# A change to a kernel

A Trainium2 kernel in raw Bass. Each change is traced through the code before it is run; then its result is given, and at the end why.

## The inputs

From the reference program:

~~~python
kernel_name = 'mk_seq_postln_d2_jaxref_r8_4bf7a7'
~~~

The reference program's inputs, by name, type and shape:

~~~text
L0_attn_x: float32 [4, 512, 128]
L0_attn_wq: float32 [1024, 128]
L0_attn_w_kv_down: float32 [64, 128]
L0_attn_w_k_up: float32 [1024, 64]
L0_attn_w_v_up: float32 [1024, 64]
L0_attn_wo: float32 [128, 1024]
L0_ffn_keys: float32 [16, 128]
L0_ffn_w1: float32 [16, 512, 128]
L0_ffn_b1: float32 [16, 512]
L0_ffn_w2: float32 [16, 128, 512]
L0_ffn_b2: float32 [16, 128]
L0_ffn_rw: float32 [16, 128]
L0_ffn_rb: float32 [16]
L1_attn_Wq: float32 [128, 128]
L1_attn_Wk: float32 [128, 128]
L1_attn_Wv: float32 [128, 128]
L1_ffn_wqkv: float32 [2, 128, 1536]
L1_ffn_q_scale: float32 [2, 64]
L1_ffn_k_scale: float32 [2, 64]
L1_ffn_wo: float32 [2, 512, 128]
L1_ffn_ln_g: float32 [2, 128]
L1_ffn_ln_b: float32 [2, 128]
L1_ffn_w1: float32 [2, 128, 682]
L1_ffn_b1: float32 [2, 682]
L1_ffn_w2: float32 [2, 341, 128]
L1_ffn_b2: float32 [2, 128]
~~~

## The kernel

This version passes the check below. Parts that the changes do not touch are left out, as marked.

~~~python
from contextlib import ExitStack
import numpy as np
import concourse.bass as bass
from concourse import mybir
ALU = mybir.AluOpType
ACT = mybir.ActivationFunctionType
AX = mybir.AxisListType
F32 = mybir.dt.float32
BF16 = mybir.dt.bfloat16
F32R = mybir.dt.float32r
P = 128
NB = 4
S = 512
D = 128
TPB = S // P
NT = NB * TPB
# ... lines 17 to 28 left out
QUADS = NH1 // 4
# ... lines 30 to 38 left out
class Preloaded:
    def __init__(self, nc, ctx, io):
        self.loads = []
        def tile(name, shape, dt=F32):
            return ctx.enter_context(nc.sbuf_tensor("pre_" + name, shape, dt))
        def load(dst, src):
            self.loads.append((dst, src))
        self.w1 = tile("w1", [P, 2, FF + FB])
        self.w2 = tile("w2", [P, 2, FB, D])
        self.b2 = tile("b2", [NE, D])
        self.iota = tile("iota", [P, NE])
        load(self.iota[:, :], io["iota"])
        load(self.b2[:, :], io["b2"])
        load(self.w1[:, :, :], io["w1T"][:, 0:2, :])
        load(self.w2[:, :, :, :], io["w2T"][:, 0:2 * FB, :].rearrange("p (e f) d -> p e f d", e=2))
        self.wq, self.wk = (tile(n, [P, QUADS * P]) for n in ("wq", "wk"))
        self.wv = tile("wv", [P, P])
        self.rot = tile("rot", [P, 4 * NB])
        self.identb = tile("identb", [P, P], BF16)
        for dst, src in ((self.wq, "c_wqT"), (self.wk, "c_wkT"), (self.wv, "c_wvT"), (self.rot, "c_rot"),
                         (self.identb, "identb")):
            load(dst[:, :], io[src])
        self.wqkv = [tile(f"wqkv{i}", [P, 3, INNER]) for i in range(LAYERS)]
        self.wo = [tile(f"wo{i}", [P, INNER // P, D]) for i in range(LAYERS)]
        self.base_c = tile("base_c", [P, TPB, 2, HD2])
        self.base_s = tile("base_s", [P, TPB, 2, HD2])
        self.qks = [tile(f"qks{i}", [P, 2, HD2]) for i in range(LAYERS)]
        self.wmask = tile("wmask", [P, 2, KEYS], BF16)
        load(self.base_c[:, :, :, :], io["cos1"])
        load(self.base_s[:, :, :, :], io["sin1"])
        load(self.wmask[:, :, :], io["wmask"])
        self.m_w1 = [tile(f"m_w1{i}", [P, 2, HID]) for i in range(LAYERS)]
        self.m_w2 = [tile(f"m_w2{i}", [P, HB, D]) for i in range(LAYERS)]
        self.m_b1 = [tile(f"m_b1{i}", [P, 2, HB]) for i in range(LAYERS)]
        self.m_lgb = [tile(f"m_lgb{i}", [P, 2]) for i in range(LAYERS)]
        for i in range(LAYERS):
            load(self.wqkv[i][:, :, :], io["wqkv"][i])
            load(self.wo[i][:, :, :], io["l_wo"][i])
            load(self.qks[i][:, 0, :], io["q_scale"][i:i + 1, :].broadcast_to([P, HD2]))
            load(self.qks[i][:, 1, :], io["k_scale"][i:i + 1, :].broadcast_to([P, HD2]))
            load(self.m_w1[i][:, :, :], io["l_w1"][i])
            load(self.m_b1[i][:, :, :], io["l_b1"][i])
            load(self.m_lgb[i][:, :], io["l_gb"][i])
# ... lines 82 to 94 stand in the diff
        self.rstd = sb("rstd", [P, NT])
        self.eps = sb("eps", [P, TPB])
        self.neg_half = sb("neg_half", [P, TPB])
        self.consts = sem("consts")
        self.stats_done = sem("stats_done")
        self.mv_done = sem("mv_done")
        self.var_done = sem("var_done")
        self.rstd_done = sem("rstd_done")
        self.norm_done = sem("norm_done")
        self.turn_mm = sem("turn_mm")
        self.turn_ev = sem("turn_ev")
    def pool(self, pool):
# ... lines 107 to 110 left out
        for b in range(NB):
            t = slice(b * TPB, (b + 1) * TPB)
            pool.wait_ge(self.mv_done, b + 1)
            nc.gpsimd.tensor_tensor(self.var[:, t], self.mv[:, t, 1], self.eps[:, :], ALU.add
# ... lines 115 to 118 left out
    def vector(self, dve):
        nc, x = self.nc, self.keep["x"]
        def moments(b):
            dve.wait_ge(self.ready, self.counts[b])
# ... lines 123 to 139 left out
    def tensor(self, pe):
        for b in range(NB):
            pe.wait_ge(self.norm_done, b + 1)
            for t in range(TPB):
                ins = self.nc.tensor.transpose(self.ps[:, self.banks[b], t * P:(t + 1) * P],
                                               self.keep["x"][:, b * TPB + t, :], self.keep["ident"][:, :])
            ins.then_inc(self.turn_mm, 1)
# ... lines 147 to 154 stand in the diff
def attention0(nc, ctx, io, keep):
    def sb(name, shape, dt=F32):
        return ctx.enter_context(nc.sbuf_tensor("a_" + name, shape, dt))
    def sem(name):
        return nc.alloc_semaphore("a_" + name)
    ps = keep["ps"]
    qk_ps = ps[:, 0, :]
    o_ps = ps[:, 6, :]
    m_ps = ps[:, 7, :]
# ... lines 164 to 178 left out
    qkT = sb("qkT", [P, 2, 2, S])
# ... lines 180 to 182 left out
    rden_x = sb("rden_x", [P, S])
    prob = sb("prob", [P, 4, S])
    probT = sb("probT", [P, 2, S])
    o_sb = sb("o_sb", [P, S])
    oT = sb("oT", [P, S])
# ... lines 188 to 194 left out
    x, xT, ident = keep["x"], keep["xT"], keep["ident"]
# ... lines 196 to 222 left out
    y_add = sem("y_add")
# ... lines 224 to 227 left out
    NI = NP0 * NB
    SCALE = HD0 ** -0.5
    norm = Norm(nc, ctx, keep, ps, [0, 1, 2, 3], y_add, [NI - NB + b + 1 for b in range(NB)], "an_")
    block = ctx.enter_context(nc.Block())
    def each(eng, step):
        for b in range(NB):
            step(b, b, False)
        with eng.Fori(1, NP0 - 1) as h:
            for b in range(NB):
                step(h * NB + b, b, False)
        for b in range(NB):
            step(NI - NB + b, b, b == NB - 1)
    def later(n):
        return not isinstance(n, int) or n > 0
# ... lines 242 to 246 left out
    def _(sp):
        def load(dst, src):
            sp.dma_start(dst, src).then_inc(w_ld, 16)
        def load_later(dst, src):
            sp.dma_start(dst, src).then_inc(o_ld, 16)
# ... lines 252 to 254 left out
        load(xT, io["xT"].rearrange("c (b n) -> c b n", b=NB))
# ... lines 256 to 260 left out
        load(ident[:, :], io["ident"])
# ... lines 262 to 267 left out
        for dst, src in keep["pre"].loads:
            sp.dma_start(dst, src).then_inc(pre_ld, 16)
        sp.wait_ge(pre_ld, 16 * len(keep["pre"].loads))
    @block.gpsimd
    def _(pool):
        nc.gpsimd.memset(ones[:, :], 1.0).then_inc(ones_set, 1)
        def rope_sum(n, w):
            pool.wait_ge(rope_mul, 2 * n + w + 1)
            wait_past(pool, qkT_mm, 2 * n + w - 1)
            nc.gpsimd.tensor_tensor(qk_r[:, w, :, :], qk_c[:, w, :, :], qk_s[:, w, :, :], ALU.add
                                    ).then_inc(rope_add, 1)
# ... lines 279 to 284 left out
        rope_sum(0, 0)
        rope_sum(0, 1)
        pool.wait_ge(ones_set, 1)
        def step(n, b, final):
            if not final:
                rope_sum(n + 1, 0)
            if later(n):
                widen(n - 1)
            if not final:
                rope_sum(n + 1, 1)
        each(pool, step)
        widen(NI - 1)
        norm.pool(pool)
    @block.scalar
    def _(act):
        act.wait_ge(set_mm, 1)
        nc.scalar.activation(wqk[:, :, P:2 * P], ps[:, 0:2, :].rearrange("p a (h n) -> p (a h) n", n=P),
                             ACT.Copy).then_inc(set_ev, 1)
        act.wait_ge(lat_mm, 1)
        nc.scalar.activation(lat[:, :, :], ps[:, 4:6, :].rearrange("p a (t l) -> p (a t) l", l=LAT), ACT.Copy
                             ).then_inc(lat_ev, 1)
        def copy_qkT(n, b, w):
            act.wait_ge(qkT_mm, 2 * n + w + 1)
            nc.scalar.activation(qkT[:, b % 2, w, :], qk_ps, ACT.Copy).then_inc(qkT_ev, 1)
# ... lines 309 to 316 left out
        def copy_pT(n, p):
            act.wait_ge(pT_mm, NU * n + 2 * p + 2)
            nc.scalar.activation(probT[:, 1, 0:width(p)], ps[:, 5, 0:width(p)], ACT.Copy).then_inc(pT_ev[1], 1)
        def copy_o(n):
            act.wait_ge(o_mm, n + 1)
            wait_past(act, o_norm, n)
            nc.scalar.activation(o_sb[:, :], o_ps, ACT.Copy).then_inc(o_ev, 1)
# ... lines 324 to 326 left out
        nc.scalar.activation(wvo[:, :, :], ps[:, 6:8, :].rearrange("p a (h n) -> p (a h) n", n=P),
                             ACT.Copy).then_inc(set_ev, 1)
        def step(n, b, final):
            exp(n, b, 0, 0)
            if later(n):
                copy_pT(n - 1, 3)
            exp(n, b, 0, 1)
            exp(n, b, 1, 0)
            if later(n):
                copy_o(n - 1)
            exp(n, b, 1, 1)
            copy_pT(n, 0)
            exp(n, b, 2, 0)
            exp(n, b, 2, 1)
            copy_pT(n, 1)
            if not final:
                copy_qkT(n + 1, b + 1, 0)
            exp(n, b, 3, 0)
            exp(n, b, 3, 1)
            if not final:
                copy_qkT(n + 1, b + 1, 1)
            copy_pT(n, 2)
        each(act, step)
        copy_pT(NI - 1, 3)
        copy_o(NI - 1)
        norm.scalar(act)
    @block.vector
    def _(dve):
        dve.wait_ge(w_ld, 16 * NWEIGHTS)
        nc.vector.tensor_scalar(wqk[:, :, 0:P], wqk[:, :, 0:P], SCALE, None, ALU.mult).then_inc(wq_scaled, 1)
        def rope(n, w):
            h = HD0 // 2
            src = qk_ps.rearrange("p (t g d) -> p t g d", t=TPB, d=HD0)
            dve.wait_ge(qk_mm, 2 * n + w + 1)
            wait_past(dve, rope_add, 2 * n + w - 1)
            nc.vector.tensor_tensor(qk_c[:, w, :, :].rearrange("p t (g d) -> p t g d", d=HD0), src,
                                    cos[:, :, None, :].broadcast_to([P, TPB, 2, HD0]), ALU.mult)
            for a in (0, h):
                ins = nc.vector.tensor_tensor(
                    qk_s[:, w, :, :].rearrange("p t (g d) -> p t g d", d=HD0)[:, :, :, a:a + h],
                    src[:, :, :, h - a:2 * h - a],
# ... lines 368 to 381 left out
        def normalise(n):
# ... lines 383 to 385 left out
            nc.vector.tensor_tensor(oT[:, :], m_ps, o_sb[:, :], ALU.mult).then_inc(o_norm, 1)
        def add_y(n, b):
            dve.wait_ge(y_mm, n + 1)
            wait_past(dve, y_add, n - NB + 1)
            ts = slice(b * TPB, (b + 1) * TPB)
            nc.vector.tensor_tensor(x[:, ts, :], m_ps.rearrange("p (t d) -> p t d", d=D), x[:, ts, :],
                                    ALU.add).then_inc(y_add, 1)
# ... lines 393 to 395 left out
        def step(n, b, final):
            before = (b - 1) % NB
            rowmax(n, b, 0, 0)
            rowmax(n, b, 0, 1)
            if later(n):
                copy_pT(n - 1, 3)
            if not final:
                rope(n + 1, 0)
            rowmax(n, b, 1, 0)
            rowmax(n, b, 1, 1)
            if later(n):
                reciprocal(n - 1, before)
            copy_pT(n, 0)
            if not final:
                rope(n + 1, 1)
            rowmax(n, b, 2, 0)
            rowmax(n, b, 2, 1)
            copy_pT(n, 1)
            if later(n):
                normalise(n - 1)
            rowmax(n, b, 3, 0)
            rowmax(n, b, 3, 1)
            copy_pT(n, 2)
            if later(n):
                add_y(n - 1, before)
        each(dve, step)
# ... lines 422 to 425 left out
        nc.vector.scalar_tensor_tensor(router[:, :], keysT[:, :], 2.0, rwT[:, :], ALU.mult, ALU.add).then_inc(rt1, 1)
        nc.vector.tensor_tensor(keys2[:, :], keysT[:, :], keysT[:, :], ALU.mult).then_inc(rt1, 1)
        norm.vector(dve)
# ... lines 429 to 434 left out
    def _(pe):
# ... lines 436 to 439 left out
        for n in range(NT):
            ins = nc.tensor.matmul(ps[:, 4 + n // 8, (n % 8) * LAT:(n % 8 + 1) * LAT],
                                   xT[:, n // TPB, (n % TPB) * P:(n % TPB + 1) * P], wdT[:, :], start=True, stop=True)
# ... lines 443 to 445 left out
        def project(n, b, w):
# ... lines 447 to 451 left out
            for t in range(TPB):
                ins = nc.tensor.matmul(qk_ps[:, t * P:(t + 1) * P], xT[:, b, t * P:(t + 1) * P],
                                       wqk[:, bass.ds(h, 1), w * P:(w + 1) * P].rearrange("p a n -> p (a n)"),
                                       start=True, stop=True)
            ins.then_inc(qk_mm, 1)
        def turn_qk(n, w):
            pe.wait_ge(rope_mul, 2 * n + 2)
            pe.wait_ge(rope_add, 2 * n + w + 1)
            if w:
                pe.wait_ge(qkT_ev, 2 * n + 1)
            for t in range(TPB):
                ins = nc.tensor.transpose(qk_ps[:, t * P:(t + 1) * P], qk_r[:, w, t, :], ident[:, :])
            ins.then_inc(qkT_mm, 1)
# ... lines 465 to 499 left out
        def spread(n):
            pe.wait_ge(r_wide, n + 1)
            wait_past(pe, y_add, n)
# ... lines 503 to 525 left out
        def step(n, b, final):
            scores(n, b, 0)
            if later(n):
                values(n - 1, (b - 1) % NB, 2)
                turn_p(n - 1, 3)
            if not final:
                project(n + 1, (b + 1) % NB, 0)
            scores(n, b, 1)
            if later(n):
                values(n - 1, (b - 1) % NB, 3)
            turn_p(n, 0)
            if not final:
                project(n + 1, (b + 1) % NB, 1)
            scores(n, b, 2)
            if isinstance(n, int) and n == 0:
                pe.wait_ge(set_ev, 2)
            values(n, b, 0)
            turn_p(n, 1)
            if not final:
                turn_qk(n + 1, 0)
            if later(n):
                spread(n - 1)
            scores(n, b, 3)
            values(n, b, 1)
            if not final:
                turn_qk(n + 1, 1)
            if later(n):
                output(n - 1)
            turn_p(n, 2)
# ... lines 555 to 565 left out
        for n in range(NT):
            if n % TPB == 0:
                pe.wait_ge(norm.turn_ev, n // TPB + 1)
            c = slice(n * NE, (n + 1) * NE)
            nc.tensor.matmul(ps[:, 5, c], xT[:, n // TPB, (n % TPB) * P:(n % TPB + 1) * P], router[:, :],
# ... lines 571 to 573 left out
def experts0(nc, ctx, io, keep):
    def sb(name, shape, dt=F32):
        return ctx.enter_context(nc.sbuf_tensor("m_" + name, shape, dt))
    def sem(name):
        return nc.alloc_semaphore("m_" + name)
    ps = keep["ps"]
    pre = keep["pre"]
    w1, w2, b2, iota = pre.w1, pre.w2, pre.b2, pre.iota
    w1p = sb("w1p", [P, 2, 2, FF], F32R)
    w2p = sb("w2p", [P, 2, 2, FB, D], F32R)
    xp = sb("xp", [P, 2, NB, S], F32R)
    gates_d = nc.dram_tensor("m_gates_d", (NE, NB * S), F32).ap()
    gate_all = sb("gate_all", [P, 2, NB * S])
    gated = sb("gated", [P, 2, S])
# ... lines 588 to 598 left out
    gatesT = sb("gatesT", [NE, NB * S])
    hid = sb("hid", [P, 2, FB, S])
    hidp = sb("hidp", [P, 2, 2, FB, S], F32R)
    x, xT, logits, ident = keep["x"], keep["xT"], keep["logits"], keep["ident"]
# ... lines 603 to 628 left out
    norm = Norm(nc, ctx, keep, ps, [0, 1, 2, 3], x_ev, [1, 2, 3, 4], "mn_")
    block = ctx.enter_context(nc.Block())
    @block.sync
    def _(sp):
        def spread(e, k):
            sp.dma_start(gate_all[:, k, :], gates_d[bass.ds(e, 1), :].broadcast_to([P, NB * S])).then_inc(g_ld[k], 16)
# ... lines 635 to 639 left out
        with sp.Fori(1, NE // 2) as pair:
            for k in range(2):
# ... lines 642 to 646 left out
                sp.dma_start(w1[:, k, :], io["w1T"][:, bass.ds(e, 1), :].rearrange("d a f -> d (a f)")
                             ).then_inc(w1_ld[k], 16)
                sp.dma_start(w2[:, k, :, :], io["w2T"][:, bass.ds(e * FB, FB), :]).then_inc(w2_ld[k], 16)
# ... lines 650 to 653 left out
    def _(pool):
# ... lines 655 to 671 left out
        with pool.Fori(1, NE // 2) as pair:
# ... lines 673 to 676 left out
        norm.pool(pool)
    @block.scalar
    def _(act):
        for b in range(NB):
            nc.scalar.activation(xp[:, 0, b, :], xT[:, b, :], ACT.Copy).then_inc(x_high, 1)
        act.wait_ge(x_low, NB)
        def gelus(n, c, k):
            def high(f):
                act.wait_ge(gelu_done, n * FB + f + 1)
                nc.scalar.activation(hidp[:, c % 2, 0, f, :], hid[:, c % 2, f, :], ACT.Copy).then_inc(high_done, 1)
# ... lines 687 to 697 left out
        for b in range(NB):
            act.wait_ge(gT_mm, b + 1)
            nc.scalar.activation(gatesT[:, b * S:(b + 1) * S], ps[0:NE, 4 + b, :], ACT.Copy).then_inc(gT_ev, 1)
        with act.Fori(0, NE // 2) as pair:
# ... lines 702 to 705 left out
        for b in range(NB):
            act.wait_ge(x_mm, b + 1)
            nc.scalar.activation(x[:, b * TPB:(b + 1) * TPB, :], ps[:, 4 + b, :].rearrange("p (t d) -> p t d", d=D),
                                 ACT.Copy).then_inc(x_ev, 1)
        norm.scalar(act)
    @block.vector
    def _(dve):
        for b in range(NB):
            dve.wait_ge(x_high, b + 1)
            nc.vector.tensor_tensor(xp[:, 1, b, :], xT[:, b, :], xp[:, 0, b, :], ALU.subtract
# ... lines 716 to 736 left out
        nc.vector.tensor_reduce(topz[:, :], tope[:, :, :], AX.X, ALU.add).then_inc(gate_step, 1)
# ... lines 738 to 746 left out
        nc.vector.tensor_reduce(gates[:, :, :], hitw[:, :, :, :].rearrange("p t k e -> p t e k"), AX.X, ALU.add
# ... lines 748 to 751 left out
        with dve.Fori(0, NE // 2) as pair:
            for k in range(2):
                for c in range(NB):
# ... lines 755 to 760 left out
                    nc.vector.tensor_tensor(gated[:, c % 2, :], ps[:, 4 + c % 2, :],
                                            gate_all[:, k, c * S:(c + 1) * S], ALU.mult).then_inc(mul_done, 1)
                    dve.wait_ge(mul_done, n + 3)
                    nc.vector.tensor_tensor(xT[:, c, :], xT[:, c, :], gated[:, c % 2, :], ALU.add
                                            ).then_inc(acc_done, 1)
        dve.wait_ge(acc_done, NB + STEPS)
        for b in range(NB):
            dve.wait_ge(b2_mm, b + 1)
            nc.vector.tensor_tensor(xT[:, b, :], ps[:, 4 + b, :], xT[:, b, :], ALU.add).then_inc(b2_add, 1)
        norm.vector(dve)
    @block.tensor
    def _(pe):
        passes = ((0, 0), (1, 0), (0, 1))
        def up(n, c, k):
            for f in range(FB):
                wait_past(pe, gelu_done, n * FB - FB + f + 1 if not isinstance(n, int) else 0)
# ... lines 777 to 784 left out
        for b in range(NB):
            for t in range(TPB):
                ins = nc.tensor.transpose(ps[0:NE, 4 + b, t * P:(t + 1) * P], gates[:, b * TPB + t, :], ident[:, :])
            ins.then_inc(gT_mm, 1)
        pe.wait_ge(gT_ev, NB)
        with pe.Fori(0, NE // 2) as pair:
# ... lines 791 to 809 left out
        for b in range(NB):
            nc.tensor.matmul(ps[:, 4 + b, :], b2[:, :], gatesT[:, b * S:(b + 1) * S], start=True, stop=True
                             ).then_inc(b2_mm, 1)
        for b in range(NB):
            pe.wait_ge(b2_add, b + 1)
            for t in range(TPB):
                ins = nc.tensor.transpose(ps[:, 4 + b, t * P:(t + 1) * P], xT[:, b, t * P:(t + 1) * P], ident[:, :])
            ins.then_inc(x_mm, 1)
        pe.wait_ge(gelu_done, FB * (STEPS + 1))
        norm.tensor(pe)
def attention1(nc, ctx, io, keep):
    def sb(name, shape, dt=F32):
        return ctx.enter_context(nc.sbuf_tensor("c_sb_" + name, shape, dt))
    def sem(name):
        return nc.alloc_semaphore("c_" + name)
    ps = keep["ps"]
    m_ps = ps[:, 7, :]
    o_ps = ps[:, 6, :]
    shT_ps = m_ps.bitcast(BF16)[:, 0:S]
    pre = keep["pre"]
    wq, wk, wv, rot, identb = pre.wq, pre.wk, pre.wv, pre.rot, pre.identb
    lead = sb("lead", [P, 2, S], F32R)
    st = sb("st", [P, 2, 4, S], F32R)
# ... lines 833 to 836 left out
    shT = sb("shT", [P, 2, S], BF16)
    oneb = sb("oneb", [P, P], BF16)
    pT = sb("pT", [P, 2, 4, TPB, S])
    oT = sb("oT", [P, S])
    rcp = sb("rcp", [P, TPB, 4])
    att = sb("att", [P, TPB, 4, HD1])
    x, xT, ident = keep["x"], keep["xT"], keep["ident"]
# ... lines 844 to 846 left out
    v_mm = sem("v_mm")
    v_ev = sem("v_ev")
# ... lines 849 to 864 left out
    x_add = sem("x_add")
    NQ = NB * QUADS
    NUNIT = 8
# ... lines 868 to 874 stand in the diff
    def exp_turn(e):
        return AHEAD + 2 * e if e < ALL - AHEAD else ALL + e
    def pair(turn):
# ... lines 878 to 893 left out
    def _(pool):
# ... lines 895 to 900 left out
        pool.wait_ge(v_ev, NB)
        def values_in(m):
            b, q = m // QUADS, m % QUADS
# ... lines 904 to 908 left out
        def add(m):
            b, q = m // QUADS, m % QUADS
            pool.wait_ge(att_done, m + 1)
            xs = x[:, b * TPB:(b + 1) * TPB, q * 32:(q + 1) * 32]
            nc.gpsimd.tensor_tensor(xs, xs, att[:, :, :, :].rearrange("p t g d -> p t (g d)"), ALU.add
                                    ).then_inc(x_add, 1)
        for m in range(NQ):
            values_in(m)
            if m >= 2:
                add(m - 2)
        add(NQ - 2)
        add(NQ - 1)
        norm.pool(pool)
    @block.scalar
    def _(act):
        def leading(m, w):
# ... lines 925 to 927 left out
            c = 2 * w * NB + m // QUADS
            src = o_ps if m == 0 and w == 1 else m_ps
            nc.scalar.activation(lead[:, w, :], src, ACT.Copy, scale=rot[:, c:c + 1]).then_inc(lead_ev, 1)
        def copy_v(b):
            act.wait_ge(v_mm, b + 1)
            nc.scalar.activation(v_all[:, b * TPB:(b + 1) * TPB, :].rearrange("p t d -> p (t d)"), o_ps, ACT.Copy
                                 ).then_inc(v_ev, 1)
        def copy_shift(m):
# ... lines 936 to 938 left out
            nc.scalar.activation(shT[:, m % 2, :], shT_ps, ACT.Copy).then_inc(sh_ev, 1)
# ... lines 940 to 946 left out
        def copy_o(m):
# ... lines 948 to 950 left out
            nc.scalar.activation(oT[:, :], o_ps, ACT.Copy).then_inc(oT_ev, 1)
        leading(0, 0)
        leading(0, 1)
        copy_v(0)
        leading(1, 0)
        copy_v(1)
        leading(1, 1)
        copy_v(2)
        leading(2, 0)
        copy_v(3)
# ... lines 961 to 982 left out
        norm.scalar(act)
    @block.vector
    def _(dve):
        def remain(m, w):
# ... lines 987 to 989 left out
            c = (2 * w + 1) * NB + m // QUADS
            src = o_ps if m == 0 and w == 1 else m_ps
            nc.vector.scalar_tensor_tensor(st[:, w, m % 4, :], src, rot[:, c:c + 1], lead[:, w, :],
# ... lines 993 to 1011 left out
        def normalise(m):
            dve.wait_ge(oT_mm, m + 1)
            if m:
                dve.wait_ge(x_add, m)
            o4 = m_ps.rearrange("p (t g c) -> p t g c", t=TPB, g=4)
# ... lines 1017 to 1068 left out
        norm.vector(dve)
    @block.tensor
    def _(pe):
        def project(m, w):
            b, q = m // QUADS, m % QUADS
# ... lines 1074 to 1079 left out
            nc.tensor.matmul(o_ps if m == 0 and w == 1 else m_ps, (wq, wk)[w][:, q * P:(q + 1) * P], xT[:, b, :],
                             start=True, stop=True).then_inc(qk_mm, 1)
        def project_v(b):
            if b:
                pe.wait_ge(v_ev, b)
            else:
                pe.wait_ge(st_done, 2)
            for t in range(TPB):
                ins = nc.tensor.matmul(o_ps[:, t * P:(t + 1) * P], xT[:, b, t * P:(t + 1) * P], wv[:, :],
                                       start=True, stop=True)
            ins.then_inc(v_mm, 1)
# ... lines 1091 to 1136 left out
        def turn_o(m):
# ... lines 1138 to 1142 left out
            for i in range(TPB):
                ins = nc.tensor.transpose(m_ps[:, i * P:(i + 1) * P], oT[:, i * P:(i + 1) * P], ident[:, :])
# ... lines 1145 to 1149 left out
        project_v(0)
# ... lines 1151 to 1153 left out
        project_v(1)
# ... lines 1155 to 1157 left out
        project_v(2)
# ... lines 1159 to 1161 left out
        project_v(3)
# ... lines 1163 to 1188 left out
        norm.tensor(pe)
def local_attention(nc, ctx, io, keep, layer):
# ... lines 1191 to 1194 left out
    def sb(name, shape, dt=F32):
        return ctx.enter_context(nc.sbuf_tensor(f"l{layer}_sb_" + name, shape, dt))
    def sem(name):
        return nc.alloc_semaphore(f"l{layer}_" + name)
    ps = keep["ps"]
    o_ps = ps[:, 6, :]
    m_ps = ps[:, 7, :]
    PAIRS = NH2 // 2
    tab_c = sb("tab_c", [P, TPB, 2, HD2])
    tab_s = sb("tab_s", [P, TPB, 2, HD2])
# ... lines 1205 to 1211 stand in the diff
    ssqc = sb("ssqc", [P, 2 * NH2])
    rn = sb("rn", [P, TPB, 2 * NH2])
    neg_half = sb("neg_half", [P, 2 * NH2])
# ... lines 1215 to 1225 left out
    prob = sb("prob", [P, 2, 2, 2 * P])
    probT = sb("probT", [P, 2, 2, 2 * P])
    rden_x = sb("rden_x", [P, NH2, HD2])
# ... lines 1229 to 1238 stand in the diff
    raw_done = sem("raw_done")
    sqr_done = sem("sqr_done")
    ssq_sum = sem("ssq_sum")
# ... lines 1242 to 1261 left out
    y_mm = sem("y_mm")
    y_add = sem("y_add")
    block = ctx.enter_context(nc.Block())
# ... lines 1265 to 1282 stand in the diff
        raw = qk_raw[:, :, :].rearrange("p w (g d) -> p w g d", d=HD2)
        def rope_s(n, t):
            pool.wait_ge(raw_done, n + 1)
            wait_past(pool, rope_add, n)
            for a in (0, h):
                ins = nc.gpsimd.tensor_tensor(
                    qk_s[:, :, :].rearrange("p w (g d) -> p w g d", d=HD2)[:, :, :, a:a + h],
                    raw[:, :, :, h - a:2 * h - a], tab(tab_s, t, a, a + h), ALU.mult)
            ins.then_inc(rope_mul, 1)
        def norms(n, t):
            pool.wait_ge(ssq_done, n + 1)
            nc.gpsimd.tensor_tensor(rn[:, t, NH2:2 * NH2], ssqc[:, NH2:2 * NH2], neg_half[:, 0:NH2], ALU.pow
                                    ).then_inc(rn_step, 1)
            pool.wait_ge(rope_add, n + 1)
            pool.wait_ge(rn_step, 2 * n + 1)
            wait_past(pool, qkT_mm, 2 * n)
            nc.gpsimd.tensor_tensor(k_n[:, :].rearrange("p (h d) -> p h d", d=HD2),
                                    qk_r[:, 1, :].rearrange("p (h d) -> p h d", d=HD2),
                                    rn[:, t, NH2:2 * NH2, None].broadcast_to([P, NH2, HD2]), ALU.mult
                                    ).then_inc(qk_norm, 1)
            nc.gpsimd.tensor_tensor(rn[:, t, 0:NH2], ssqc[:, 0:NH2], neg_half[:, 0:NH2], ALU.pow
                                    ).then_inc(rn_step, 1)
            pool.wait_ge(rn_step, 2 * n + 2)
# ... lines 1306 to 1309 left out
                                    ones[:, None, :].broadcast_to([P, NH2, HD2]), ALU.mult).then_inc(r_wide, 1)
        pool.wait_ge(tab_done, 3)
        rope_s(0, 0)
# ... lines 1313 to 1321 stand in the diff
        act.wait_ge(inited, 4)
        def copy_qk(n):
            act.wait_ge(qk_mm, n + 1)
            wait_past(act, rope_mul, n)
            wait_past(act, c_mul, n)
            wait_past(act, sqr_done, n)
            nc.scalar.activation(qk_raw[:, :, :], ps[:, 0:2, :], ACT.Copy).then_inc(raw_done, 1)
        def squares(n):
            act.wait_ge(raw_done, n + 1)
            wait_past(act, ssq_sum, n)
            nc.scalar.activation(sqr[:, :], qk_raw[:, :, :].rearrange("p a n -> p (a n)"), ACT.Square
                                 ).then_inc(sqr_done, 1)
        def copy_v(n, t):
            act.wait_ge(v_mm, n + 1)
            nc.scalar.activation(v[:, t, :], m_ps, ACT.Copy).then_inc(v_ev, 1)
        def copy_qT(n, t):
            act.wait_ge(qkT_mm, 2 * n + 1)
            nc.scalar.activation(qT[:, t % 2, :, :], ps[:, 0, :].rearrange("p (a n) -> p a n", n=P), ACT.Copy
                                 ).then_inc(qkT_ev, 1)
        def copy_kT(n, t):
            act.wait_ge(qkT_mm, 2 * n + 2)
            k4 = ps[:, 1, :].rearrange("p (a n) -> p a n", n=P)
            nc.scalar.activation(kT[:, t % 2, :, WIN:KEYS], k4, ACT.Copy).then_inc(qkT_ev, 1)
            nc.scalar.activation(kT[:, (t + 1) % 2, :, 0:WIN], k4[:, :, P - WIN:P], ACT.Copy).then_inc(qkT_ev, 1)
# ... lines 1346 to 1357 left out
        def copy_pT(n, t, k):
            act.wait_ge(pT_mm, PAIRS * n + k + 1)
            c = slice(0 if t else P, 2 * P)
            nc.scalar.activation(probT[:, 1, :, c], ps[:, 5, :].rearrange("p (i c) -> p i c", i=2)[:, :, c],
                                 ACT.Copy).then_inc(pT_ev[1], 1)
        def copy_o(n):
            act.wait_ge(o_mm, n + 1)
            wait_past(act, o_norm, n)
            nc.scalar.activation(o_sb[:, :], o_ps, ACT.Copy).then_inc(o_ev, 1)
        copy_qk(0)
        squares(0)
        copy_v(0, 0)
        copy_qk(1)
        copy_qT(0, 0)
        copy_kT(0, 0)
        squares(1)
        copy_v(1, 1)
# ... lines 1375 to 1405 stand in the diff
        for a in (0, h):
            nc.vector.tensor_tensor(tab_s[:, :, :, a:a + h], base_s[:, :, :, a:a + h],
                                    qks[:, None, :, h - a:2 * h - a].broadcast_to([P, TPB, 2, h]), ALU.mult
# ... lines 1409 to 1411 left out
        def rope_c(n, t):
            dve.wait_ge(raw_done, n + 1)
            wait_past(dve, rope_add, n)
            nc.vector.tensor_tensor(qk_c[:, :, :].rearrange("p w (g d) -> p w g d", d=HD2), raw,
                                    tab(tab_c, t, 0, HD2), ALU.mult).then_inc(c_mul, 1)
        def rope_sum(n):
            dve.wait_ge(rope_mul, n + 1)
            dve.wait_ge(c_mul, n + 1)
            wait_past(dve, qkT_mm, 2 * n)
            nc.vector.tensor_tensor(qk_r[:, :, :], qk_c[:, :, :], qk_s[:, :, :], ALU.add).then_inc(rope_add, 1)
        def squares(n):
            dve.wait_ge(sqr_done, n + 1)
            nc.vector.tensor_reduce(ssq[:, :], sqr[:, :].rearrange("p (g d) -> p g d", d=HD2), AX.X, ALU.add
                                    ).then_inc(ssq_sum, 1)
            dve.wait_ge(ssq_sum, n + 1)
            wait_past(dve, rn_step, 2 * n)
            nc.vector.tensor_scalar(ssqc[:, :], ssq[:, :], 1e-24, None, ALU.max).then_inc(ssq_done, 1)
# ... lines 1429 to 1446 left out
        def normalise(n):
            dve.wait_ge(r_mm, n + 1)
            dve.wait_ge(o_ev, n + 1)
            wait_past(dve, y_mm, n)
# ... lines 1451 to 1478 stand in the diff
        add_y(NT - 1)
# ... lines 1480 to 1499 stand in the diff
                ins = nc.tensor.transpose(ps[:, w, a * P:(a + 1) * P], src[:, a * P:(a + 1) * P], ident[:, :])
            ins.then_inc(qkT_mm, 1)
        def scores(n, t, m):
# ... lines 1503 to 1519 left out
        def turn_p(n, t, k):
            pe.wait_ge(exp_done, PAIRS * n + k + 1)
            wait_past(pe, pT_ev[k % 2], 2 * n + k // 2)
            for i in range(2):
                for a in range(0 if t else 1, 2):
                    ins = nc.tensor.transpose(ps[:, 4 + k % 2, (2 * i + a) * P:(2 * i + a + 1) * P],
                                              prob[:, k % 2, i, a * P:(a + 1) * P], ident[:, :])
            ins.then_inc(pT_mm, 1)
        def values(n, t, m):
            for j in range(2):
                pe.wait_ge(pT_ev[j], 2 * n + m + 1)
            if m == 0:
                wait_past(pe, o_ev, n)
                pe.wait_ge(v_ev, n + 1)
# ... lines 1534 to 1538 left out
                                               v[:, (t + a - 1) % TPB, u * HD2:(u + 1) * HD2],
                                               probT[:, j, i, a * P:(a + 1) * P], start=(a == 1),
                                               stop=(a == 0 or t == 0), skip_group_check=True)
            if m == 1:
# ... lines 1543 to 1549 stand in the diff
            ins.then_inc(r_mm, 1)
        def output(n):
            pe.wait_ge(o_norm, n + 1)
            for a in range(4):
# ... lines 1554 to 1583 stand in the diff
        output(NT - 1)
def gated_mlp(nc, ctx, io, keep, layer):
    def sb(name, shape, dt=F32):
        return ctx.enter_context(nc.sbuf_tensor(f"g{layer}_sb_" + name, shape, dt))
    def sem(name):
        return nc.alloc_semaphore(f"g{layer}_" + name)
    ps = keep["ps"]
    pre = keep["pre"]
    w1, w2, b1, lgb = pre.m_w1[layer], pre.m_w2[layer], pre.m_b1[layer], pre.m_lgb[layer]
    hT = sb("hT", [P, S])
# ... lines 1594 to 1599 left out
    hn = sb("hn", [P, TPB, D])
    hnT = sb("hnT", [P, 2, S])
    gl = sb("gl", [P, 2, S])
    hid = sb("hid", [P, 2, HB, S])
    x, xT, ident = keep["x"], keep["xT"], keep["ident"]
    inited = sem("inited")
# ... lines 1606 to 1620 left out
    y_add = sem("y_add")
    x2_mm = sem("x2_mm")
    x2_ev = sem("x2_ev")
    block = ctx.enter_context(nc.Block())
    @block.gpsimd
    def _(pool):
        nc.gpsimd.memset(eps[:, :], EPS).then_inc(inited, 1)
        nc.gpsimd.memset(neg_half[:, :], -0.5).then_inc(inited, 1)
        nc.gpsimd.memset(hT[:, 0:1], 0.0).then_inc(inited, 1)
        nc.gpsimd.memset(hid[:, :, HB - 1, :], 1.0).then_inc(inited, 1)
        pool.wait_ge(inited, 4)
        for b in range(NB):
            t = slice(b * TPB, (b + 1) * TPB)
            pool.wait_ge(mv_done, b + 1)
            nc.gpsimd.tensor_tensor(var[:, t], mv[:, t, 1], eps[:, :], ALU.add).then_inc(var_done, 1)
# ... lines 1636 to 1638 left out
    def _(act):
        act.wait_ge(inited, 4)
        def shift(b):
            act.wait_ge(x1_mm, b + 1)
            nc.scalar.activation(hT[0:64, :], ps[0:64, 0, :], ACT.Copy).then_inc(x1_ev, 1)
            nc.scalar.activation(hT[64:P, 1:S], ps[64:P, 0, 0:S - 1], ACT.Copy).then_inc(x1_ev, 1)
# ... lines 1645 to 1650 left out
        for b in range(NB):
# ... lines 1652 to 1658 left out
                    act.wait_ge(hid_done, n - 1)
                nc.scalar.activation(gl[0:r, n % 2, :], ps[0:r, 3 + n % 2, :], ACT.Gelu, bias=b1[0:r, 1, k:k + 1]
                                     ).then_inc(gelu_done, 1)
# ... lines 1662 to 1668 stand in the diff
        def moments(b):
            dve.wait_ge(h_mm, b + 1)
            for t in range(TPB):
# ... lines 1672 to 1687 left out
        for b in range(NB):
            for k in range(HB):
# ... lines 1690 to 1699 left out
                nc.vector.scalar_tensor_tensor(hid[0:r, b % 2, k, :], ps[0:r, 5 + n % 2, :], b1[0:r, 0, k:k + 1],
                                               gl[0:r, n % 2, :], ALU.add, ALU.mult).then_inc(hid_done, 1)
            dve.wait_ge(y_mm, b + 1)
            ts = slice(b * TPB, (b + 1) * TPB)
            nc.vector.tensor_tensor(x[:, ts, :], ps[:, 7, :].rearrange("p (t d) -> p t d", d=D), x[:, ts, :],
                                    ALU.add).then_inc(y_add, 1)
    @block.tensor
    def _(pe):
        def turn(bank, src, done):
            for t in range(TPB):
                ins = nc.tensor.transpose(ps[:, bank, t * P:(t + 1) * P], src(t), ident[:, :])
            ins.then_inc(done, 1)
# ... lines 1712 to 1715 left out
        def turn_h(b):
            pe.wait_ge(x1_ev, 2 * (b + 1))
            pe.wait_ge(inited, 3)
            if b:
                pe.wait_ge(hn_done, b)
            turn(1, lambda t: hT[:, t * P:(t + 1) * P], h_mm)
# ... lines 1722 to 1742 left out
        def down(b):
            pe.wait_ge(hid_done, HB * (b + 1))
            if b:
                pe.wait_ge(x2_ev, b)
# ... lines 1747 to 1755 left out
        for b in range(NB):
# ... lines 1757 to 1762 left out
            pe.wait_ge(y_add, b + 1)
            turn(7, lambda t: x[:, b * TPB + t, :], x2_mm)
def save_x(nc, ctx, keep):
    saved = nc.alloc_semaphore("x3_saved")
    block = ctx.enter_context(nc.Block())
# ... lines 1768 to 1770 left out
def finish(nc, ctx, keep, out):
    ps = keep["ps"]
    summed = nc.alloc_semaphore("f_summed")
    stored = nc.alloc_semaphore("f_stored")
    norm = Norm(nc, ctx, keep, ps, [0, 1, 2, 3], summed, [1, 2, 3, 4], "fn_")
    block = ctx.enter_context(nc.Block())
    x, x3 = keep["x"], keep["x3"]
    @block.gpsimd
    def _(pool):
        norm.pool(pool)
    @block.vector
    def _(dve):
        for b in range(NB):
            ts = slice(b * TPB, (b + 1) * TPB)
            nc.vector.tensor_tensor(x[:, ts, :], x[:, ts, :], x3[:, ts, :], ALU.add).then_inc(summed, 1)
        norm.vector(dve)
    @block.sync
    def _(sp):
        for b in range(NB):
            ts = slice(b * TPB, (b + 1) * TPB)
            sp.wait_ge(norm.norm_done, b + 1)
            sp.dma_start(out[b].rearrange("(t p) d -> p t d", p=P), x[:, ts, :]).then_inc(stored, 16)
        sp.wait_ge(stored, 16 * NB)
def program(nc, io, out):
    with ExitStack() as ctx:
        def tile(name, shape):
            return ctx.enter_context(nc.sbuf_tensor("keep_" + name, shape, F32))
        def run(phase, *args):
            with nc.cleanup_on_exit(), ExitStack() as inner:
                phase(nc, inner, *args)
# ... lines 1801 to 1808 stand in the diff
        run(save_x, keep)
        for layer in range(LAYERS):
            run(local_attention, io, keep, layer)
# ... lines 1812 to 1819 left out
def shape_constants():
# ... lines 1821 to 1823 left out
    c["ident"] = np.eye(P, dtype=f32)
# ... lines 1825 to 1827 left out
    cos, sin = rotary(S, HD0)
    first = np.where(np.arange(HD0) < HD0 // 2, -1, 1).astype(f32)
    c["cos0"], c["sin0"] = cos, sin * first
# ... lines 1831 to 1835 left out
    cos, sin = rotary(S, HD2)
    half = np.arange(0, HD2, 2, dtype=f32)
    base = (half + f32(0.4 * HD2)) / f32(1.4 * HD2)
    power = (np.arange(S, dtype=f32) - S // 2) / f32(WIN // 2)
# ... lines 1840 to 1842 left out
    c["sin1"] = np.stack([8 * sin * scale * first, sin / scale * first], 1)\
# ... lines 1844 to 1848 left out
def layouts(i):
    a = {}
    x = i["L0_attn_x"]
    a["x"] = x.reshape(NT, P, D).transpose(1, 0, 2)
    a["xT"] = x.reshape(NB * S, D).T
# ... lines 1854 to 1864 left out
    a["w2T"] = i["L0_ffn_w2"].reshape(NE, D, FB, P).transpose(3, 0, 2, 1).reshape(P, NE * FB, D)
# ... lines 1866 to 1870 left out
    a["wqkv"] = i["L1_ffn_wqkv"].reshape(LAYERS, D, 3, INNER)
    a["l_wo"] = i["L1_ffn_wo"].reshape(LAYERS, INNER // P, P, D).transpose(0, 2, 1, 3)
    a["q_scale"], a["k_scale"] = i["L1_ffn_q_scale"], i["L1_ffn_k_scale"]
    a["l_w1"] = i["L1_ffn_w1"].reshape(LAYERS, D, 2, HID)
# ... lines 1875 to 1880 left out
def kernel(**inputs):
# ... lines 1882 to 1887 left out
    io = {name: nc.dram_tensor(name, a.shape, mybir.dt.from_np(a.dtype), kind="ExternalInput").ap()
          for name, a in arrays.items()}
    out = nc.dram_tensor("out", (NB, S, D), F32, kind="ExternalOutput").ap()
# ... lines 1891 to 1893 left out
~~~

## The check

Each version is built for the chip and then run in the instruction-level simulator with its race detector on. The run must end, and the outputs must be finite and agree with the reference within bounds. A version can fail by a data race, a semaphore race, a deadlock, NaN or inf, wrong values, a read of memory that it has not written, or a refusal by the build. The simulator fills memory that was never written with NaN and refuses most reads of bytes that still belong to an earlier tile.

## Change 1, to the kernel above

~~~diff
--- before.py
+++ after.py
@@ -82,13 +82,18 @@
             for k in range(HB):
                 r = HROWS[k] + (k == HB - 1)
                 load(self.m_w2[i][0:r, k, :], io["l_w2"][i, k * P:k * P + r, :])
+def shift_halves(nc, keep, src, b, done):
+    full = keep["xT_full"]
+    nc.scalar.activation(full[0:64, b, 0:S], src[0:64, :], ACT.Copy)
+    nc.scalar.activation(full[64:P, b, 1:S + 1], src[64:P, :], ACT.Copy).then_inc(done, 1)
 class Norm:
-    def __init__(self, nc, ctx, keep, ps, banks, ready, counts, prefix):
+    def __init__(self, nc, ctx, keep, ps, banks, ready, counts, prefix, shifted=False):
         def sb(name, shape):
             return ctx.enter_context(nc.sbuf_tensor(prefix + name, shape, F32))
         def sem(name):
             return nc.alloc_semaphore(prefix + name)
         self.nc, self.keep, self.ps, self.banks, self.ready, self.counts = nc, keep, ps, banks, ready, counts
+        self.shifted = shifted
         self.stats = sb("stats", [P, NT, 6])
         self.mv = sb("mv", [P, NT, 2])
         self.var = sb("var", [P, NT])
@@ -147,8 +152,11 @@
     def scalar(self, act):
         for b in range(NB):
             act.wait_ge(self.turn_mm, b + 1)
-            self.nc.scalar.activation(self.keep["xT"][:, b, :], self.ps[:, self.banks[b], :],
-                                      ACT.Copy).then_inc(self.turn_ev, 1)
+            if self.shifted:
+                shift_halves(self.nc, self.keep, self.ps[:, self.banks[b], :], b, self.turn_ev)
+            else:
+                self.nc.scalar.activation(self.keep["xT"][:, b, :], self.ps[:, self.banks[b], :],
+                                          ACT.Copy).then_inc(self.turn_ev, 1)
 def wait_past(eng, sem, count):
     if not isinstance(count, int) or count > 0:
         eng.wait_ge(sem, count)
@@ -868,7 +876,7 @@
     ALL = NQ * NUNIT
     AHEAD = 11
     SCALE = HD1 ** -0.5
-    norm = Norm(nc, ctx, keep, ps, [0, 1, 2, 3], x_add, [QUADS * (b + 1) for b in range(NB)], "cn_")
+    norm = Norm(nc, ctx, keep, ps, [0, 1, 2, 3], x_add, [QUADS * (b + 1) for b in range(NB)], "cn_", shifted=True)
     block = ctx.enter_context(nc.Block())
     def max_turn(k):
         return k if k < AHEAD else 2 * k - AHEAD + 1
@@ -1205,7 +1213,6 @@
     pre = keep["pre"]
     wqkv, wo, qks = pre.wqkv[layer], pre.wo[layer], pre.qks[layer]
     base_c, base_s, wmask, identb = pre.base_c, pre.base_s, pre.wmask, pre.identb
-    hT = sb("hT", [P, P])
     qk_raw = sb("qk_raw", [P, 2, INNER])
     sqr = sb("sqr", [P, 2 * INNER])
     ssq = sb("ssq", [P, 2 * NH2])
@@ -1229,10 +1236,9 @@
     ones = sb("ones", [P, HD2])
     o_sb = sb("o_sb", [P, INNER])
     oT = sb("oT", [P, INNER])
-    x, ident = keep["x"], keep["ident"]
+    x, xs, ident = keep["x"], keep["xT_full"], keep["ident"]
     inited = sem("inited")
     tab_done = sem("tab_done")
-    hT_done = sem("hT_done")
     qk_mm = sem("qk_mm")
     v_mm = sem("v_mm")
     v_ev = sem("v_ev")
@@ -1265,18 +1271,12 @@
     def tab(tile, t, a, b):
         return tile[:, t, :, a:b][:, :, None, :].broadcast_to([P, 2, NH2, b - a])
     def each_tile(eng, step):
-        for t in range(TPB):
-            step(t, t)
-        with eng.Fori(1, NB) as b:
-            for t in range(TPB):
-                step(TPB * b + t, t)
-    def first(n):
-        return isinstance(n, int) and n == 0
+        for n in range(NT):
+            step(n, n % TPB)
     @block.gpsimd
     def _(pool):
         nc.gpsimd.memset(neg_half[:, :], -0.5).then_inc(inited, 1)
         nc.gpsimd.memset(prob[:, :, :, :], 0.0).then_inc(inited, 1)
-        nc.gpsimd.memset(keep["xT_pad"], 0.0).then_inc(inited, 1)
         nc.gpsimd.memset(ones[:, :], 1.0).then_inc(inited, 1)
         pool.wait_ge(inited, 4)
         h = HD2 // 2
@@ -1313,9 +1313,11 @@
         norms(0, 0)
         rope_s(1, 1)
         def step(n, t):
-            norms(n + 1, (t + 1) % TPB)
+            if n + 1 < NT:
+                norms(n + 1, (t + 1) % TPB)
             widen(n)
-            rope_s(n + 2, (t + 2) % TPB)
+            if n + 2 < NT:
+                rope_s(n + 2, (t + 2) % TPB)
         each_tile(pool, step)
     @block.scalar
     def _(act):
@@ -1375,31 +1377,28 @@
         def step(n, t):
             exps(n, t, 0)
             exps(n, t, 1)
-            if not first(n):
+            if n:
                 copy_o(n - 1)
             copy_pT(n, t, 1)
-            copy_qk(n + 2)
+            if n + 2 < NT:
+                copy_qk(n + 2)
             exps(n, t, 2)
             exps(n, t, 3)
-            copy_qT(n + 1, (t + 1) % TPB)
+            if n + 1 < NT:
+                copy_qT(n + 1, (t + 1) % TPB)
             copy_pT(n, t, 3)
-            copy_kT(n + 1, (t + 1) % TPB)
-            squares(n + 2)
-            copy_v(n + 2, (t + 2) % TPB)
+            if n + 1 < NT:
+                copy_kT(n + 1, (t + 1) % TPB)
+            if n + 2 < NT:
+                squares(n + 2)
+            if n + 2 < NT:
+                copy_v(n + 2, (t + 2) % TPB)
         each_tile(act, step)
         copy_o(NT - 1)
     @block.vector
     def _(dve):
-        def shifted(n, t):
-            b = n // TPB % NB
-            wait_past(dve, v_mm, n)
-            full = keep["xT_full"]
-            nc.vector.tensor_copy(hT[0:64, :], full[0:64, bass.ds(b, 1), bass.ds(t * P + 1, P)]
-                                  .rearrange("p a n -> p (a n)")).then_inc(hT_done, 1)
-            nc.vector.tensor_copy(hT[64:P, :], full[64:P, bass.ds(b, 1), bass.ds(t * P, P)]
-                                  .rearrange("p a n -> p (a n)")).then_inc(hT_done, 1)
+        nc.vector.memset(xs[64:P, :, 0:1], 0.0).then_inc(inited, 1)
         dve.wait_ge(inited, 4)
-        shifted(0, 0)
         h = HD2 // 2
         nc.vector.tensor_tensor(tab_c[:, :, :, :], base_c[:, :, :, :],
                                 qks[:, None, :, :].broadcast_to([P, TPB, 2, HD2]), ALU.mult).then_inc(tab_done, 1)
@@ -1451,28 +1450,28 @@
             nc.vector.tensor_tensor(oT[:, :], m_ps, o_sb[:, :], ALU.mult).then_inc(o_norm, 1)
         def add_y(n):
             dve.wait_ge(y_mm, n + 1)
-            xt = x[:, bass.ds(n, 1), :].rearrange("p a d -> p (a d)")
-            nc.vector.tensor_tensor(xt, m_ps[:, 0:D], xt, ALU.add).then_inc(y_add, 1)
-        shifted(1, 1)
+            nc.vector.tensor_tensor(x[:, n, :], m_ps[:, 0:D], x[:, n, :], ALU.add).then_inc(y_add, 1)
         rope_c(0, 0)
         squares(0)
         rope_sum(0)
         rope_c(1, 1)
         def step(n, t):
-            shifted(n + 2, (t + 2) % TPB)
             rowmax(n, t, 0)
             rowmax(n, t, 1)
-            squares(n + 1)
+            if n + 1 < NT:
+                squares(n + 1)
             copy_pT(n, t, 0)
-            rope_sum(n + 1)
+            if n + 1 < NT:
+                rope_sum(n + 1)
             rowmax(n, t, 2)
             rowmax(n, t, 3)
-            if not first(n):
+            if n:
                 normalise(n - 1)
             copy_pT(n, t, 2)
             reciprocal(n, t)
-            rope_c(n + 2, (t + 2) % TPB)
-            if not first(n):
+            if n + 2 < NT:
+                rope_c(n + 2, (t + 2) % TPB)
+            if n:
                 add_y(n - 1)
         each_tile(dve, step)
         normalise(NT - 1)
@@ -1480,20 +1479,20 @@
     @block.tensor
     def _(pe):
         pe.wait_ge(inited, 4)
-        def project_qk(n):
-            pe.wait_ge(hT_done, 2 * (n + 1))
+        def shifted(n, t):
+            return xs[:, n // TPB, t * P:(t + 1) * P]
+        def project_qk(n, t):
             wait_past(pe, raw_done, n)
             wait_past(pe, qkT_ev, 3 * (n - 1))
             for w in range(2):
-                ins = nc.tensor.matmul(ps[:, w, :], hT[:, :], wqkv[:, w, :], start=True, stop=True)
+                ins = nc.tensor.matmul(ps[:, w, :], shifted(n, t), wqkv[:, w, :], start=True, stop=True)
             ins.then_inc(qk_mm, 1)
-        def project_v(n):
-            pe.wait_ge(hT_done, 2 * (n + 1))
+        def project_v(n, t):
             wait_past(pe, y_add, n - 2)
             wait_past(pe, v_ev, n)
-            nc.tensor.matmul(m_ps, hT[:, :], wqkv[:, 2, :], start=True, stop=True).then_inc(v_mm, 1)
+            nc.tensor.matmul(m_ps, shifted(n, t), wqkv[:, 2, :], start=True, stop=True).then_inc(v_mm, 1)
         def turn_qk(n, w):
-            pe.wait_ge(raw_done, n + 2)
+            pe.wait_ge(raw_done, min(n + 2, NT))
             pe.wait_ge(qk_norm if w else rope_add, n + 1)
             src = k_n if w else qk_r[:, 0, :]
             for a in range(4):
@@ -1543,7 +1542,7 @@
                 ins.then_inc(o_mm, 1)
         def spread(n):
             pe.wait_ge(r_wide, n + 1)
-            pe.wait_ge(v_ev, n + 3)
+            pe.wait_ge(v_ev, min(n + 3, NT))
             for a in range(PAIRS):
                 ins = nc.tensor.transpose(m_ps[:, a * P:(a + 1) * P],
                                           rden_x[:, 2 * a:2 * a + 2, :].rearrange("p g d -> p (g d)"), ident[:, :])
@@ -1554,30 +1553,34 @@
                 ins = nc.tensor.matmul(m_ps[:, 0:D], oT[:, a * P:(a + 1) * P], wo[:, a, :],
                                        start=(a == 0), stop=(a == 3))
             ins.then_inc(y_mm, 1)
-        project_qk(0)
-        project_v(0)
-        project_qk(1)
-        project_v(1)
+        project_qk(0, 0)
+        project_v(0, 0)
+        project_qk(1, 1)
+        project_v(1, 1)
         turn_qk(0, 0)
         turn_qk(0, 1)
         def step(n, t):
             scores(n, t, 0)
-            if not first(n):
+            if n:
                 values(n - 1, (t - 1) % TPB, 1)
-            project_qk(n + 2)
+            if n + 2 < NT:
+                project_qk(n + 2, (t + 2) % TPB)
             turn_p(n, t, 0)
             turn_p(n, t, 1)
             scores(n, t, 1)
             values(n, t, 0)
-            if not first(n):
+            if n:
                 spread(n - 1)
-            turn_qk(n + 1, 0)
+            if n + 1 < NT:
+                turn_qk(n + 1, 0)
             turn_p(n, t, 2)
-            turn_qk(n + 1, 1)
+            if n + 1 < NT:
+                turn_qk(n + 1, 1)
             turn_p(n, t, 3)
-            if not first(n):
+            if n:
                 output(n - 1)
-            project_v(n + 2)
+            if n + 2 < NT:
+                project_v(n + 2, (t + 2) % TPB)
         each_tile(pe, step)
         values(NT - 1, TPB - 1, 1)
         spread(NT - 1)
@@ -1662,7 +1665,7 @@
             if b + 1 < NB:
                 copy_hn(b + 1)
             act.wait_ge(x2_mm, b + 1)
-            nc.scalar.activation(xT[:, b, :], ps[:, 7, :], ACT.Copy).then_inc(x2_ev, 1)
+            shift_halves(nc, keep, ps[:, 7, :], b, x2_ev)
     @block.vector
     def _(dve):
         dve.wait_ge(inited, 4)
@@ -1801,8 +1804,7 @@
         ps = ctx.enter_context(nc.psum_tensor("ps", [P, 8, 512], F32))
         xT_full = tile("xT", [P, NB, S + 1])
         keep = dict(ps=ps, x=tile("x", [P, NT, D]), logits=tile("logits", [P, NT, NE]), ident=tile("ident", [P, P]),
-                    xT_full=xT_full, xT=xT_full[:, :, 1:S + 1], xT_pad=xT_full[:, :, 0:1],
-                    pre=Preloaded(nc, ctx, io))
+                    xT_full=xT_full, xT=xT_full[:, :, 1:S + 1], pre=Preloaded(nc, ctx, io))
         for phase in (attention0, experts0, attention1):
             run(phase, io, keep)
         keep["x3"] = tile("x3", [P, NT, D])
~~~

### Trace

1. The diff, hunk by hunk.
- New `shift_halves`: two ScalarE copies from a PSUM bank into `xT_full`. Partitions 0:64 go to columns 0:S, partitions 64:P to columns 1:S+1. Only the second carries `then_inc(done, 1)`.
- `Norm` gains the flag `shifted`, and `Norm.scalar` calls `shift_halves` with `turn_ev` when it is set.
- `attention1` builds its `Norm` with `shifted=True` (banks 0 to 3).
- `local_attention`: `hT` and `hT_done` are removed, and `xs` names `xT_full`.
- `each_tile` becomes a Python loop over n = 0..15. `first` is removed.
- The Pool memset of `xT_pad` is removed, which leaves three Pool increments of `inited`.
- The Pool, ScalarE, VectorE and PE steps gain guards `n + 1 < NT` and `n + 2 < NT`.
- The VectorE `shifted` copies are removed, with their `v_mm` wait. A VectorE memset of `xs[64:P, :, 0:1]` is added and increments `inited`.
- `add_y` indexes `x[:, n, :]` statically.
- PE: the projections read `xs` directly. The `raw_done` and `v_ev` waits are clamped to NT.
- `gated_mlp`: the copy out of bank 7 becomes `shift_halves` with `x2_ev`.
- `keep` drops `xT_pad`.

2. Layout. The old `hT` took low partitions from `full` column `t*P+1`, which is token `t*P`, and high partitions from column `t*P`, which is token `t*P-1` or the zero pad. The new layout puts token j at column j for low partitions and at column j+1 for high partitions. Reading `xs[:, b, t*P:(t+1)*P]` gives low tokens 0..127 at t=0 and high tokens pad, 0..126. At t=3 it reads columns 384..511, with high tokens 383..510. The values match the old ones. The printed `gated_mlp` lines name `xT` only for the replaced write; other readers would be in lines left out.

3. Who writes the bytes read? Low columns 0..511 and high columns 1..512 come from `shift_halves` in an earlier phase. High column 0 comes from the new memset. `pe.wait_ge(inited, 4)` stands before `project_qk(0, 0)`. `inited` counts three Pool memsets plus one VectorE memset, a total of 4, so only all four meet the wait. `dve.wait_ge(inited, 4)` follows VectorE's own memset and cannot block it. This closes.

4. Operands. `shift_halves` reads PSUM and writes SBUF on ScalarE, with matching start partitions 0 and 64, in fp32. The passing `shift(b)` in `gated_mlp` has the same form. The memset starts at partition 64 with an element step of 513. The matmul's stationary operand is a contiguous fp32 [128, 128] slice. All are legal as printed.

5. Removed waits. `shifted` carried `wait_past(dve, v_mm, n)`, which protected `hT` only, and `hT` is gone. Could `hT_done` have ordered PSUM use? The new waits must stand without it.
- Banks 0 and 1: `project_qk(n)` waits `raw_done >= n` (the read by `copy_qk(n-1)`) and `qkT_ev >= 3(n-1)`. For n=2 that is 3, all reads after turn 0. Turn 1 comes later, behind `raw_done >= 3`.
- Bank 7: `project_v(n)` waits `y_add >= n-2` and `v_ev >= n`. For `project_v(5)` in step 3, `y_add >= 3` covers `add_y(2)`, which follows `output(2)`, which waited on `o_norm >= 3`.
- `project_v(2)` has no earlier `add_y` and waits `v_ev >= 2`.

Neither bank leaned on `hT_done`.

6. Counts at the end of the loop. `copy_qk` runs for 0, 1 and then n+2 ≤ 15, so `raw_done` ends at 16. `turn_qk(15, w)` waits min(17, 16) = 16, which is met, and `turn_qk(14)` waits 16. `v_ev` ends at 16. `spread(13)` waits 16, and `spread(14)` and `spread(15)` are clamped to 16. `rope_sum(15)` waits `qkT_mm >= 30`, which turns 0..14 give. `norms(15)` waits `rn_step >= 31`, reached by its own first increment. The waits of `scores`, `exps`, `widen`, `rowmax` and `reciprocal` are in lines left out.

7. Bank 7 in the tail. `spread(14)` overwrites what `add_y(13)` reads, and no `project_v(16)` now carries the wait `y_add >= 14`. Is it ordered another way? `spread(14)` waits `r_wide >= 15`. On VectorE, `add_y(13)` comes last in step 14, after `reciprocal(14)`, so `widen(14)` does not cover it. In PE step 15, `turn_p(15, 0)` waits `exp_done >= 61` before `spread(14)`, and `rowmax(15, 0)` follows `add_y(13)` on VectorE. The waits inside `exps` and `scores` that would carry this order are left out. After the loop, `values(15, 3, 1)` waits on `pT_ev[0] >= 32`, which comes from VectorE `copy_pT(15, 2)`, issued before `add_y(14)`. `spread(15)` then waits `r_wide >= 16`, and `reciprocal(15)` is also issued before `add_y(14)`.

8. Follow that last case. In the old code `spread(15)` waited `v_ev >= 18`. That came through `project_v(17)`, which waited `y_add >= 15`, the completion of `add_y(14)`. Now `project_v(17)` is skipped and the wait is clamped to 16. The VectorE order in step 15 is `normalise(14)`, `copy_pT(15, 2)`, `reciprocal(15)`, `add_y(14)`. PE runs `output(14)`, `values(15, 3, 1)`, `spread(15)`. The printed waits of `spread(15)` are `r_wide >= 16` and `v_ev >= 16`, and neither lies downstream of `add_y(14)`. The last PE wait on `y_add` is 13, in `project_v(15)`. The hunk shows `spread` from its `def` line to the transposes, so no hidden wait lies there. ScalarE's `pT_ev[1]` comes from `copy_pT(15, 3)`, which waits only on `pT_mm`. The transposes write `m_ps[:, 0:P]` while `add_y(14)` reads `m_ps[:, 0:D]`. Nothing printed orders them. The Trainium skill, "PSUM — Partial Sum Buffer", states that two engines on one bank and quadrant collide and must be guarded by a semaphore.

9. The split increment. In `gated_mlp`, `down(b)` waits `x2_ev >= b` before writing bank 7, and the first copy, which reads partitions 0:64, has no increment. The same PSUM skill page calls ScalarE's queue strict FIFO and says an attached increment fires on that instruction's completion. It does not say the earlier copy is complete by then. This is a possible second race, met after layer 0's `local_attention`. In `attention1`, no printed line reuses banks 0 to 3 after `turn_ev`.

10. Weighing. Values, initialisation and the counts traced close on printed lines. Unrolling adds instructions but no buffer space, and `hT` is freed. The first fault is the lost order between VectorE's `add_y` reading bank 7 and the next `spread` writing it. It is shown for `add_y(14)` against `spread(15)`, and may arise a tile earlier. The order is missing on every schedule, so the race detector should report it in layer 0 of `local_attention`. The forecast is a data race on PSUM bank 7.

Verdict before the run: it fails with a data race (chance of passing: 8 in 100).

### Result

The version failed with a data race.

~~~text
PsumBankConflict: PSUM bank conflict (core 0): PE WRITE(ps) and the earlier DVE READ(ps) both use PSUM bank 7, partitions 0-31, and nothing orders them: the earlier instruction is DVE instruction #1759 and engine PE is only synchronized with DVE instructions through #1758.
Prior Instruction I-9124 : DVE TensorTensor wait:S[l0_y_mm]>=15 out=[dt.float32@keep_x_set+1792:[[2048, 128], [1, 128]]] in=[dt.float32@ps_set+3584:[[4096, 128], [1, 128]], dt.float32@keep_x_set+1792:[[2048, 128], [1, 128]]] op=AluOpType.add  update:S[l0_y_add]++1
Current Instruction I-10506 :  PE Matmult wait:S[l0_v_ev]>=16 out=[dt.float32@ps_set+3584:[[4096, 128], [1, 128]]] in=[dt.float32@keep_ident_set:[[128, 128], [1, 128]], dt.float32@l0_sb_rden_x_set:[[512, 128], [1, 128]]] start_tensor_calc=True stop_tensor_calc=True is_transpose=True tile_size=(128, 128) tile_position=(0, 0) 
~~~

## Trying a fix

Step 8 found this fault: DVE #1759 is `add_y(14)`, waiting `l0_y_mm>=15`; the PE transpose waiting `l0_v_ev>=16` opens `spread(15)`. A repair can supply `y_add >= n` inside `spread(n)`, which covers every tile whether or not a later `project_v` exists.

~~~diff
--- before.py
+++ after.py
@@ -1544,4 +1544,5 @@
             pe.wait_ge(r_wide, n + 1)
             pe.wait_ge(v_ev, min(n + 3, NT))
+            wait_past(pe, y_add, n)
             for a in range(PAIRS):
                 ins = nc.tensor.transpose(m_ps[:, a * P:(a + 1) * P],
~~~

`spread(15)` now waits `y_add >= 15`, the completion of `add_y(14)`, and `spread(14)` waits 14. No cycle arises: `add_y(14)` needs `output(14)`, which PE issues before `spread(15)`. Earlier tiles already had the same count through `project_v`. The remaining risk is a second fault in `gated_mlp`, where `shift_halves` increments only after its second copy; the message numbers instructions per engine in order, so that increment likely covers both copies. A left-out reader of `xT` is a smaller risk. Chance of passing: 85 in 100.

The patched version passed the check.

The pass confirms that `wait_past(pe, y_add, n)` closes the reported pair; the patched version was not run on a chip. It cures the fault. For n ≤ 13 `project_v(n + 2)` already waits the same count on PE, so the wait is new only at n = 14 and 15, and the pair at n = 14 was likely ordered already. The wait need not stand inside `spread(n)`: any place on PE after `output(n - 1)` and before `spread(n)` gives the same order. It takes back no part of the change.

## Why change 1 failed

The rule comes from the message and the Trainium skill, "PSUM — Partial Sum Buffer": two engines on one bank and quadrant need a semaphore between them; a collision raises an error and corrupts reads. Before the change the look-ahead `project_v(n + 2)` gave it: PE itself waited `y_add >= n` there, ahead of `spread(n)`. The guard `n + 2 < NT` drops that wait for n = 14 and 15; the clamped `v_ev` wait does not replace it. A chip is exposed too (not run): an overlap collides, or `add_y` adds transposed `rden_x` into `x`.

The trace in hindsight. Step 8 decided it: it rebuilt the chain through the dropped projection and named the pair that the message reports.

Step 7 left `spread(14)` against `add_y(13)` open, and the failing run went past it with no report, so the earlier race that step 10 allowed did not arise. Step 7 missed a printed wait: `values(15, 3, 0)` stands before `spread(14)` and waits `pT_ev[0] >= 31`, which likely comes from VectorE's `copy_pT(15, 0)` (body left out), issued after `add_y(13)`. Its count 61 rests on `PAIRS` = 4, from an unprinted `NH2`; the count 32 follows from the printed wait, and only its source, VectorE's `copy_pT`, is left out.

Step 9 inferred the bank 7 write of `down` from left-out lines. The single increment in `shift_halves` remains in the patched version; the checker accepted it, which settles nothing on the chip. Step 2 left unprinted readers of `xT` open; the pass shows none that the new layout breaks in the check.

To carry over. When look-ahead steps past the last tile are dropped and a wait is clamped with `min(..., NT)`, list the waits that the dropped steps made on their own engine, and what the unclamped count implied about the other engines. Then check each reuse of a shared PSUM bank in the last trips for an order that remains, by a semaphore or by the engine's own earlier waits.
